# A change to a kernel

A Trainium2 kernel in Tile for eight cores. Each change is traced through the code before it is run; then its result is given, and at the end why.

## The inputs

From the reference program:

~~~python
kernel_name = 'mk_xattn_seq_d2_seqx_r8_557a71'
~~~

The reference program's inputs, by name, type and shape, before any split over the cores:

~~~text
x: bfloat16 [2, 512, 160]
ctx_2048: bfloat16 [2, 154, 256]
fside_S_0: bfloat16 [512]
L0_xattn_W_q: bfloat16 [160, 160]
L0_xattn_W_k: bfloat16 [256, 160]
L0_xattn_W_v: bfloat16 [256, 160]
L0_xattn_W_k_ip: bfloat16 [256, 160]
L0_xattn_W_v_ip: bfloat16 [256, 160]
L0_xattn_W_out: bfloat16 [160, 160]
L0_xattn_b_out: bfloat16 [160]
L1_xattn_a1_wq: bfloat16 [160, 1280]
L1_xattn_a1_wk: bfloat16 [160, 1280]
L1_xattn_a1_wv: bfloat16 [160, 1280]
L1_xattn_a1_wo: bfloat16 [1280, 160]
L1_xattn_a1_bo: bfloat16 [160]
L1_xattn_a2_wq: bfloat16 [160, 1280]
L1_xattn_a2_wk: bfloat16 [256, 1280]
L1_xattn_a2_wv: bfloat16 [256, 1280]
L1_xattn_a2_wo: bfloat16 [1280, 160]
L1_xattn_a2_bo: bfloat16 [160]
L1_xattn_ff_w1: bfloat16 [160, 1280]
L1_xattn_ff_b1: bfloat16 [1280]
L1_xattn_ff_w2: bfloat16 [640, 160]
L1_xattn_ff_b2: bfloat16 [160]
L1_xattn_ln1_g: bfloat16 [160]
L1_xattn_ln1_b: bfloat16 [160]
L1_xattn_ln2_g: bfloat16 [160]
L1_xattn_ln2_b: bfloat16 [160]
L1_xattn_ln3_g: bfloat16 [160]
L1_xattn_ln3_b: bfloat16 [160]
~~~

## The kernel

This version passes the check below. Parts that the changes do not touch are left out, as marked.

~~~python
import math
import concourse.bass as bass
from concourse import mybir
BF = mybir.dt.bfloat16
F32 = mybir.dt.float32
ACTF = mybir.ActivationFunctionType
ALU = mybir.AluOpType
AX = mybir.AxisListType
GROUPS = [list(range(8))]
SHIFT = 30.0
DEN_LIMIT = 1e28
WARM0 = 2
WARM1 = 1
HEAT0 = (0, 0, 3)
HEAT2 = 1
HEAT = (1, 2, 3, 1, 2, 3)
def input_shard_spec():
    grp = ("core_b", "hbm")
    return {
        "x": ("core_a", grp, None),
        "ctx_2048": ("core_a", None, None),
        "fside_S_0": (grp,),
        "L1_xattn_a1_wq": (None, grp),
        "L1_xattn_a1_wk": (None, grp),
        "L1_xattn_a1_wv": (None, grp),
        "L1_xattn_a1_wo": (grp, None),
    }
class Kernel:
    def __init__(self, tc, ins, outs, pool, psum):
        self.tc, self.nc, self.ins, self.out = tc, tc.nc, ins, outs[0]
        self.pool, self.psum = pool, psum
        self.run_pool = None
        self.t = {}
    def sb(self, name, shape, dtype=BF):
        t = (self.run_pool or self.pool).tile(list(shape), dtype, name=name)
        self.t[name] = t
        return t
    def big(self, dtype=F32):
        n = 1024 if dtype == F32 else 2048
        return self.psum.tile([128, n], dtype, name="big", tag="big", bufs=2)
    def sm(self, dtype=F32):
        n = 512 if dtype == F32 else 1024
        return self.psum.tile([128, n], dtype, name="sm", tag="sm", bufs=2)
    def pre(self, dtype=F32):
        n = 512 if dtype == F32 else 1024
        return self.psum.tile([128, n], dtype, name="pre", tag="pre", bufs=1)
    def warm(self, n, src):
        ps = self.pre()
        for _ in range(n):
            self.nc.tensor.matmul(ps[:], self.t["fill"][:, 0:128], src, start=True, stop=True)
    def acc(self):
        return self.psum.tile([128, 512], F32, name="acc", tag="acc", bufs=1)
    def acopy(self, out, in_):
        self.nc.scalar.copy(out, in_)
    def vcopy(self, out, in_):
        self.nc.vector.tensor_copy(out=out, in_=in_)
    def gcopy(self, out, in_):
        self.nc.gpsimd.tensor_copy(out=out, in_=in_)
    def rsqrt(self, out, in_, scale, half_ln, eps=None):
        kw = {} if eps is None else dict(bias=eps)
        self.nc.scalar.activation(out=out, in_=in_, func=ACTF.Ln, scale=scale, **kw)
        self.nc.scalar.activation(out=out, in_=out, func=ACTF.Exp, scale=-0.5, bias=half_ln)
    def load(self):
        nc, sb = self.nc, self.sb
        I = lambda n: self.ins[n]
        L0 = lambda n: self.ins["L0_xattn_" + n]
        L1 = lambda n: self.ins["L1_xattn_" + n]
        k80 = lambda ap: ap.rearrange("(p k) n -> p k n", p=80)
        e128 = lambda ap: ap.rearrange("(p k) n -> p k n", p=128)
        k128 = lambda ap: ap.rearrange("(k p) n -> p k n", p=128)
        def ld(eng, name, shape, src):
            t = sb(name, shape)
            eng.dma_start(out=t[:], in_=src)
        sp, act, g = nc.sync, nc.scalar, nc.gpsimd
        ld(sp, "x", [128, 160], I("x")[0])
        ld(act, "ctx", [77, 2, 256], I("ctx_2048")[0].rearrange("(k p) e -> p k e", p=77))
        ld(sp, "W_q", [80, 2, 160], k80(L0("W_q")[:, :]))
        ld(act, "W_k", [128, 2, 160], e128(L0("W_k")[:, :]))
        ld(sp, "W_k_ip", [128, 2, 160], e128(L0("W_k_ip")[:, :]))
        ld(sp, "W_v", [128, 2, 160], e128(L0("W_v")[:, :]))
        nc.scalar.preload_act_table_set("natural_log_exp_and_others")
        ld(sp, "W_v_ip", [128, 2, 160], e128(L0("W_v_ip")[:, :]))
        ld(sp, "W_out", [80, 2, 160], k80(L0("W_out")[:, :]))
        for nm in ("wq", "wk"):
            t = sb("a1_" + nm, [80, 2, 384])
            sp.dma_start(out=t[:, :, 0:320], in_=k80(L1("a1_" + nm)[:, :]))
        ld(sp, "a1_wv", [80, 2, 320], k80(L1("a1_wv")[:, :]))
        ld(sp, "a2_wk", [128, 2, 1280], e128(L1("a2_wk")[:, :]))
        ld(sp, "a2_wv", [128, 2, 1280], e128(L1("a2_wv")[:, :]))
        t = sb("a1_wo", [128, 3, 160])
        sp.dma_start(out=t[:, 0:2, :], in_=k128(L1("a1_wo")[0:256, :]))
        nc.vector.memset(t[64:128, 2, :], 0.0)
        sp.dma_start(out=t[0:64, 2, :], in_=L1("a1_wo")[256:320, :])
        ld(sp, "a2_wq", [80, 2, 1280], k80(L1("a2_wq")[:, :]))
        ld(sp, "a2_wo", [128, 10, 160], k128(L1("a2_wo")[:, :]))
        t = sb("ff_w1", [81, 2, 1280])
        sp.dma_start(out=t[0:80], in_=k80(L1("ff_w1")[:, :]))
        sp.dma_start(out=t[80:81, 1, :], in_=L1("ff_b1")[:].unsqueeze(0))
        ld(sp, "ff_w2", [128, 5, 160], L1("ff_w2")[:, :].rearrange("(p m) n -> p m n", p=128))
    def load_small(self, part):
        nc, sb, t, g = self.nc, self.sb, self.t, self.nc.gpsimd
        L1 = lambda n: self.ins["L1_xattn_" + n]
        row = lambda ap: ap[:].unsqueeze(0)
        if part == 0:
            mask = sb("mask", [128, 1])
            g.dma_start(out=mask[:], in_=self.ins["fside_S_0"][:].unsqueeze(1))
            brow = sb("brow", [1, 4, 160])
            g.dma_start(out=brow[:, 0, :], in_=row(self.ins["L0_xattn_b_out"]))
        names = ("ln1",) if part == 0 else ("ln2", "ln3")
        for nm in names:
            gain = sb(nm + "_g", [128, 160])
            g.dma_start(out=gain[:], in_=L1(nm + "_g")[:].unsqueeze(0).broadcast_to([128, 160]))
            shift = sb(nm + "_b", [1, 160])
            g.dma_start(out=shift[:], in_=row(L1(nm + "_b")))
        if part == 1:
            for k, nm in enumerate(("a1_bo", "a2_bo", "ff_b2")):
                g.dma_start(out=t["brow"][:, k + 1, :], in_=row(L1(nm)))
    def band(self, name, shape, width, base, pattern):
        g = self.nc.gpsimd
        t = self.sb(name, shape)
        g.memset(t[:], 1.0)
        neg = [[-a, n] for a, n in pattern]
        g.affine_select(out=t[:], in_=t[:], compare_op=ALU.is_ge, fill=0.0, base=base, pattern=pattern,
                        channel_multiplier=1)
        g.affine_select(out=t[:], in_=t[:], compare_op=ALU.is_ge, fill=0.0, base=width - 1 - base, pattern=neg,
                        channel_multiplier=-1)
        return t
    def consts(self):
        nc, sb, g, v = self.nc, self.sb, self.nc.gpsimd, self.nc.vector
        fill = sb("fill", [128, 512])
        v.memset(fill[:], 0.0)
        self.pe4 = nc.tensor.partition_id() & 4
        self.warm(WARM0, fill[:])
        ones = sb("ones", [128, 128])
        v.memset(ones[:], 1.0)
        t = sb("VXA", [128, 20, 13])
        v.memset(t[:, :, 8:9], 1.0)
        zoz = sb("zoz", [1, 384])
        v.memset(zoz[:], 0.0)
        v.memset(zoz[:, 128:256], 1.0)
        zrow = sb("zrow", [1, 320])
        v.memset(zrow[:], 0.0)
        self.eps = sb("eps", [128, 1], F32)
        v.memset(self.eps[:], 1e-5)
        self.half_ln = sb("half_ln", [128, 1], F32)
        v.memset(self.half_ln[:], 10 * math.log(2.0))
        self.shift = sb("shift", [128, 1], F32)
        v.memset(self.shift[:], -SHIFT)
        ident = sb("ident", [128, 128])
        g.memset(ident[:], 0.0)
        g.affine_select(out=ident[:], in_=ident[:], compare_op=ALU.not_equal, fill=1.0, base=0,
                        pattern=[[-1, 128]], channel_multiplier=1)
        hm = self.band("hm", [128, 16], 8, 0, [[-8, 16]])
        jm = sb("jm", [128, 4], F32)
        v.tensor_reduce(out=jm[:], in_=hm[:].rearrange("p (g j) -> p j g", j=4), axis=AX.X, op=ALU.add)
        qm4 = sb("qm4", [128, 1], F32)
        v.tensor_reduce(out=qm4[:], in_=hm[:, 0::5], axis=AX.X, op=ALU.add)
        self.dve4 = v.partition_id() & 4
        self.band("b32", [128, 4], 32, 0, [[-32, 4]])
        self.band("b22", [128, 4], 22, 0, [[-32, 4]])
        self.band("m80", [80, 20], 4, 0, [[-4, 20]])
        self.band("b26", [128, 4], 26, 0, [[-32, 4]])
    def casts(self):
        sb = self.sb
        self.maskf = sb("maskf", [128, 1], F32)
        self.gcopy(self.maskf[:], self.t["mask"][:])
    def consts_late(self):
        sb, g = self.sb, self.nc.gpsimd
        t = sb("V2A", [128, 20, 65])
        g.memset(t[:, :, 64:65], 1.0)
        t = sb("V2B", [128, 5, 4, 65])
        self.gcopy(t[:, :, :, 64:65], self.t["b26"][:].unsqueeze(1).unsqueeze(3).broadcast_to([128, 5, 4, 1]))
        sb("KT2", [128, 10, 160])
        t = sb("V1", [128, 4, 5, 65])
        g.memset(t[:, :, :, 64:65], 1.0)
        t = sb("halves", [128, 128])
        for h in range(2):
            self.gcopy(t[:, 64 * h:64 * h + 64].rearrange("p (a b) -> p a b", b=4),
                       self.t["ident"][:].rearrange("p (a h b) -> p h a b", h=2, b=4)[:, h])
        t = sb("a2a_in", [128, 8, 160])
        g.memset(t[:], 0.0)
        t = sb("O1", [128, 4, 6, 64])
        g.memset(t[:, :, 5, :], 0.0)
        t = sb("nT3", [81, 2, 128])
        g.memset(t[:], 1.0)
        for nm in ("a1_wq", "a1_wk"):
            self.gcopy(self.t[nm][:, :, 320:384], self.t[nm][:, :, 256:320])
        self.load_small(1)
    def consts_safe(self):
        sb, g = self.sb, self.nc.gpsimd
        hot = sb("hot", [128, 20])
        g.memset(hot[:], 0.0)
        g.affine_select(out=hot[:], in_=hot[:], compare_op=ALU.not_equal, fill=1.0, base=0, pattern=[[-1, 20]],
                        channel_multiplier=1)
        def fold(name, shape, src):
            o = sb(name, shape, F32)
            self.nc.vector.tensor_reduce(out=o[:], in_=src, axis=AX.X, op=ALU.add)
            return o
        def rows(name, shape, src, n):
            o = sb(name, shape)
            self.gcopy(o[:], src.unsqueeze(n).broadcast_to(shape))
        fold("blk4", [128, 4], hot[:].rearrange("p (a i) -> p i a", i=4))
        rows("sel4", [128, 5, 128], fold("grp4", [128, 5], hot[:].rearrange("p (a i) -> p a i", i=4))[:], 2)
        h8 = hot[:, 0:16].rearrange("p (a i j) -> p a j i", i=4, j=2)
        lo = fold("grp8", [128, 2, 2], h8)
        sel8 = sb("sel8", [128, 3, 2, 128])
        self.gcopy(sel8[:, 0:2], lo[:].unsqueeze(3).broadcast_to([128, 2, 2, 128]))
        hi = fold("grp2", [128, 2], hot[:, 16:20].rearrange("p (i j) -> p j i", j=2))
        self.gcopy(sel8[:, 2], hi[:].unsqueeze(2).broadcast_to([128, 2, 128]))
        b8 = sb("b8", [128, 4, 2], F32)
        h2 = hot[:].rearrange("p (a j) -> p a j", j=2)
        for i in range(4):
            self.nc.vector.tensor_reduce(out=b8[:, i, :], in_=h2[:, i::4, :].rearrange("p a j -> p j a"), axis=AX.X,
                                         op=ALU.add)
        fold("blk8", [128, 4], b8[:])
        selB = sb("selB", [128, 5, 4, 32])
        g.memset(selB[:], 0.0)
        g.affine_select(out=selB[:, 0:4], in_=selB[:, 0:4], compare_op=ALU.not_equal, fill=1.0, base=0,
                        pattern=[[-1, 4], [-4, 4], [0, 32]], channel_multiplier=1)
        g.affine_select(out=selB[:, 4], in_=selB[:, 4], compare_op=ALU.not_equal, fill=1.0, base=-16,
                        pattern=[[-1, 4], [0, 32]], channel_multiplier=1)
        selB2 = sb("selB2", [128, 5, 4, 32])
        g.memset(selB2[:], 0.0)
        g.affine_select(out=selB2[:], in_=selB2[:], compare_op=ALU.not_equal, fill=1.0, base=0,
                        pattern=[[-4, 5], [-1, 4], [0, 32]], channel_multiplier=1)
        mrow = sb("mrow", [128, 128])
        g.memset(mrow[:], 0.0)
    def prep0(self):
        nc, sb, t = self.nc, self.sb, self.t
        mm = nc.tensor.matmul
        ident = t["ident"]
        pt = self.sm(BF)
        for k in range(2):
            nc.tensor.transpose(pt[0:80, 128 * k:128 * k + 128], t["x"][:, k::2], ident[:])
        xT = sb("xT", [80, 2, 128])
        self.vcopy(xT[:].rearrange("p a b -> p (a b)"), pt[0:80, 0:256])
        ps = self.sm()
        for e in range(2):
            o = ps[:, 164 * e:164 * e + 164]
            c0 = t["ctx"][:, 0, e::2]
            c1 = t["ctx"][:, 1, e::2]
            mm(o[:, 4:81], c0, ident[0:77, 0:77], start=True, stop=True)
            mm(o[:, 81:154], c1, ident[0:77, 0:73], start=True, stop=True)
            mm(o[:, 0:4], c1, ident[0:77, 73:77], start=True, stop=True)
            mm(o[:, 154:164], c1, ident[0:77, 63:73], start=True, stop=True)
        cT = sb("ctxT", [128, 2, 164])
        self.acopy(cT[:].rearrange("p e c -> p (e c)"), ps[:, 0:328])
        sq = sb("sq", [128, 2, 4])
        psQ = self.big()
        for kc in range(2):
            mm(psQ[:, 0:128], t["W_q"][:, kc, 0:128], xT[:, kc, :], start=kc == 0, stop=kc == 1)
        self.idle(WARM1)
        KT = sb("KT", [128, 2, 164])
        psK = self.big()
        for o, w, a, b in ((0, "W_k", 4, 164), (160, "W_k_ip", 0, 4)):
            for kc in range(2):
                mm(psK[:, o:o + b - a], t[w][:, kc, 0:128], cT[:, kc, a:b], start=kc == 0, stop=kc == 1)
        self.acopy(KT[:, 0, :], psK[:, 0:164])
        QM = sb("QM", [128, 4, 128])
        QM4 = sb("QM4", [128, 128])
        QX = sb("QX", [32, 4, 128])
        bq = lambda ps, P, n: ps[0:P, 0:128].unsqueeze(1).broadcast_to([P, n, 128])
        bj = lambda P, n: t["jm"][0:P, 0:n].unsqueeze(2).broadcast_to([P, n, 128])
        nc.vector.tensor_tensor(out=QM[:], in0=bq(psQ, 128, 4), in1=bj(128, 4), op=ALU.mult)
        nc.vector.tensor_tensor(out=sq[:], in0=cT[:, :, 0:4], in1=cT[:, :, 0:4], op=ALU.mult)
        self.gram()
        def last_heads():
            ps4 = self.acc()
            for kc in range(2):
                for j in range(4):
                    mm(ps4[32 * j:32 * j + 32, 0:128], t["W_q"][:, kc, 128:160], xT[:, kc, :], start=kc == 0, stop=kc == 1)
            for o, w, a, b in ((128, "W_k", 4, 164), (288, "W_k_ip", 0, 4)):
                for kc in range(2):
                    for j in range(4):
                        mm(ps4[32 * j:32 * j + 32, o:o + b - a], t[w][:, kc, 128:160], cT[:, kc, a:b],
                           start=kc == 0, stop=kc == 1)
            self.vcopy(KT[:, 1, :], ps4[:, 128:292])
            nc.vector.tensor_scalar(out=QM4[:], in0=ps4[:, 0:128], scalar1=t["qm4"][:], scalar2=None, op0=ALU.mult)
            nc.vector.tensor_tensor(out=QX[:], in0=bq(ps4, 32, 4), in1=bj(32, 4), op=ALU.mult)
            for nm, c in (("KI", 0), ("KI4", 1)):
                o = sb(nm, [128, 4, 4])
                nc.gpsimd.tensor_tensor(out=o[:], in0=KT[:, c, 160:164].unsqueeze(1).broadcast_to([128, 4, 4]),
                                        in1=t["b32"][:].unsqueeze(2).broadcast_to([128, 4, 4]), op=ALU.mult)
        self.last_heads = last_heads
        self.rest = lambda: (self.gram_rest(), self.gram_evac())
    def persistent(self, f):
        run_pool, self.run_pool = self.run_pool, None
        f()
        self.run_pool = run_pool
    def gram(self):
        nc, sb, t = self.nc, self.sb, self.t
        mm = nc.tensor.matmul
        cT = t["ctxT"]
        self.psG = ps = self.pre()
        for kc in range(2):
            mm(ps[:, 0:164], cT[:, kc, 4:132], cT[:, kc, :], start=kc == 0, stop=kc == 1)
    def gram_rest(self):
        nc, t, ps = self.nc, self.t, self.psG
        mm, cT = nc.tensor.matmul, t["ctxT"]
        for kc in range(2):
            for j in range(4):
                mm(ps[32 * j:32 * j + 32, 164:328], cT[:, kc, 132:164], cT[:, kc, :], start=kc == 0, stop=kc == 1)
        for kc in range(2):
            mm(ps[:, 328:332], t["ones"][:], t["sq"][:, kc, :], start=kc == 0, stop=kc == 1)
    def gram_evac(self):
        nc, sb, t, ps = self.nc, self.sb, self.t, self.psG
        inv = sb("inv", [128, 4], F32)
        nc.vector.tensor_scalar(out=inv[:], in0=ps[:, 328:332], scalar1=1e-24, scalar2=None, op0=ALU.max)
        G = sb("G", [128, 2, 164])
        self.vcopy(G[:].rearrange("p a b -> p (a b)"), ps[:, 0:328])
        t["GA"] = G[:, 0, 4:164]
        GX = sb("GX", [128, 4, 128])
        nc.gpsimd.tensor_tensor(out=GX[:], in0=G[:, 1, 4:132].unsqueeze(1).broadcast_to([128, 4, 128]),
                                in1=t["b22"][:].unsqueeze(2).broadcast_to([128, 4, 128]), op=ALU.mult)
        GY = sb("GY", [128, 4, 32])
        nc.gpsimd.tensor_tensor(out=GY[:], in0=G[:, 1, 132:164].unsqueeze(1).broadcast_to([128, 4, 32]),
                                in1=t["b22"][:].unsqueeze(2).broadcast_to([128, 4, 32]), op=ALU.mult)
    def values0(self):
        nc, sb, t = self.nc, self.sb, self.t
        mm = nc.tensor.matmul
        cT = t["ctxT"]
        ps = self.pre()
        for kc in range(2):
            mm(ps[:, 0:160], cT[:, kc, 4:132], t["W_v"][:, kc, :], start=kc == 0, stop=kc == 1)
        for kc in range(2):
            for j in range(4):
                mm(ps[32 * j:32 * j + 32, 160:320], cT[:, kc, 132:164], t["W_v"][:, kc, :], start=kc == 0, stop=kc == 1)
        for k in range(2):
            for kc in range(2):
                mm(ps[0:80, 320 + 4 * k:324 + 4 * k], t["W_v_ip"][:, kc, k::2], cT[:, kc, 0:4],
                   start=kc == 0, stop=kc == 1)
        return ps
    def values0_evac(self, ps):
        nc, sb, t, g = self.nc, self.sb, self.t, self.nc.gpsimd
        inv, G = t["inv"], t["G"]
        VXA = t["VXA"]
        vb = sb("vb", [128, 168])
        self.vcopy(vb[:, 0:160], ps[:, 160:320])
        self.vcopy(vb[0:80, 160:168], ps[0:80, 320:328])
        self.vcopy(VXA[:, :, 0:8], ps[:, 0:160].rearrange("p (h d) -> p h d", d=8))
    def values0_late(self):
        nc, sb, t, g = self.nc, self.sb, self.t, self.nc.gpsimd
        inv, G, VXA, vb = t["inv"], t["G"], t["VXA"], t["vb"]
        VXB = sb("VXB", [128, 4, 4, 13])
        VX4 = sb("VX4", [128, 4, 13])
        tipB = sb("tipB", [128, 4])
        nc.vector.tensor_tensor(out=tipB[:], in0=G[:, 1, 0:4], in1=inv[:], op=ALU.mult)
        nc.vector.tensor_tensor(out=VXA[:, :, 9:13], in0=G[:, 0, 0:4].unsqueeze(1).broadcast_to([128, 20, 4]),
                                in1=inv[:].unsqueeze(1).broadcast_to([128, 20, 4]), op=ALU.mult)
        b22 = t["b22"]
        bm = lambda n: b22[:].unsqueeze(2).unsqueeze(3).broadcast_to([128, 4, 4, n])
        b4 = lambda n: b22[:].unsqueeze(2).broadcast_to([128, 4, n])
        v = vb[:, 0:160].rearrange("p (g j d) -> p g j d", j=4, d=8)
        self.gcopy(VXB[:, :, :, 8:9], bm(1))
        self.gcopy(VX4[:, :, 8:9], b4(1))
        g.tensor_tensor(out=VX4[:, :, 0:8], in0=v[:, 4], in1=b4(8), op=ALU.mult)
        g.tensor_tensor(out=VXB[:, :, :, 0:8], in0=v[:, 0:4], in1=bm(8), op=ALU.mult)
        g.tensor_tensor(out=VX4[:, :, 9:13], in0=tipB[:].unsqueeze(1).broadcast_to([128, 4, 4]), in1=b4(4), op=ALU.mult)
        for j in range(4):
            self.gcopy(VXB[:, :, j, 9:13], VX4[:, :, 9:13])
        vd = sb("vd", [80, 2, 20, 4])
        for k in range(2):
            g.tensor_tensor(out=vd[:, k], in0=vb[0:80, 160 + 4 * k:164 + 4 * k].unsqueeze(1).broadcast_to([80, 20, 4]),
                            in1=t["m80"][:].unsqueeze(2).broadcast_to([80, 20, 4]), op=ALU.mult)
    def ip_out(self):
        nc, sb, t = self.nc, self.sb, self.t
        ps = self.pre()
        for k in range(2):
            nc.tensor.matmul(ps[0:80, 0:160], t["vd"][:, k].rearrange("p h n -> p (h n)"), t["W_out"][:, k, :],
                             start=k == 0, stop=k == 1)
        VW = sb("VW", [80, 160])
        self.late = lambda: self.vcopy(VW[:], ps[0:80, 0:160])
    def prep2(self):
        nc, t = self.nc, self.t
        mm = nc.tensor.matmul
        cT = t["ctxT"]
        KT2 = t["KT2"]
        for q in range(4):
            ps = self.bg_tile()
            pr = range(3 * q, min(10, 3 * q + 3))
            for n, p in enumerate(pr):
                for kc in range(2):
                    mm(ps[:, 160 * n:160 * n + 160], t["a2_wk"][:, kc, 128 * p:128 * p + 128], cT[:, kc, 0:160],
                       start=kc == 0, stop=kc == 1)
            yield
            self.bg_copy(KT2[:, 3 * q:3 * q + len(pr), :].rearrange("p a b -> p (a b)"), ps[:, 0:160 * len(pr)])
            yield
        for c0, n in ((0, 512), (512, 512), (1024, 256)):
            ps = self.bg_tile()
            for kc in range(2):
                mm(ps[:, 0:n], cT[:, kc, 0:128], t["a2_wv"][:, kc, c0:c0 + n], start=kc == 0, stop=kc == 1)
            yield
            self.bg_copy(t["V2A"][:, c0 // 64:(c0 + n) // 64, 0:64], ps[:, 0:n].rearrange("p (h d) -> p h d", d=64))
            yield
            ps = self.bg_tile()
            for kc in range(2):
                for j in range(4):
                    mm(ps[32 * j:32 * j + 32, 0:n], cT[:, kc, 128:160], t["a2_wv"][:, kc, c0:c0 + n],
                       start=kc == 0, stop=kc == 1)
            yield
            i0, ni = c0 // 256, n // 256
            nc.vector.tensor_tensor(out=t["V2B"][:, i0:i0 + ni, :, 0:64],
                                    in0=ps[:, 0:n].rearrange("p (i k d) -> p i k d", k=4, d=64),
                                    in1=t["b26"][:].unsqueeze(1).unsqueeze(3).broadcast_to([128, ni, 4, 64]), op=ALU.mult)
            yield
    def bg(self, n, copy=None, tile=None):
        if self.fast:
            self.bg_copy = copy or self.vcopy
            self.bg_tile = tile or self.pre
            for _ in range(n):
                next(self.background, None)
    def heat(self, n, ps):
        if self.fast:
            for _ in range(n):
                self.nc.tensor.matmul(ps[:, 0:512], self.t["fill"][:, 0:128], self.t["fill"][:], start=True, stop=True)
    def idle(self, n, src=None):
        if self.fast:
            self.warm(n, self.t["fill"][:] if src is None else src)
    def max_to_rows(self):
        ps = self.sm(BF)
        self.nc.tensor.transpose(ps[:, 0:128], self.t["mrow"][:], self.t["ident"][:])
        mT = self.run_pool.tile([128, 128], BF, name="mT", tag="mT", bufs=1)
        self.vcopy(mT[:], ps[:, 0:128])
        return mT
    def max_blocks(self, mT, mask):
        o = self.run_pool.tile([128, 512], BF, name="mblk", tag="mblk", bufs=1)
        self.nc.vector.tensor_tensor(out=o[:].rearrange("p (i r) -> p i r", i=4),
                                     in0=mT[:].unsqueeze(1).broadcast_to([128, 4, 128]),
                                     in1=self.t[mask][:].unsqueeze(2).broadcast_to([128, 4, 128]), op=ALU.mult)
        return o
    def layer_norm_T(self, ps, k, out, heat=0, fill=None):
        nc, sb = self.nc, self.sb
        st = sb(f"st{k}", [128, 6], F32)
        nc.vector.bn_stats(out=st[:], in_=ps)
        mv = sb(f"mv{k}", [128, 2], F32)
        nc.vector.bn_aggr(out=mv[:], in_=st[:])
        rs = sb(f"rs{k}", [128, 1], F32)
        self.rsqrt(rs[:], mv[:, 1:2], 1.0, 0.0, eps=self.eps[:])
        xc = sb(f"xc{k}", [128, 160], F32)
        nc.vector.scalar_tensor_tensor(out=xc[:], in0=ps, scalar=mv[:, 0:1], in1=self.t[f"ln{k + 1}_g"][:],
                                       op0=ALU.subtract, op1=ALU.mult)
        self.split_hi(ps, k)
        if fill and k == 0:
            fill()
        xh = sb(f"xh{k}", [128, 160])
        nc.vector.tensor_scalar(out=xh[:], in0=xc[:], scalar1=rs[:], scalar2=None, op0=ALU.mult)
        if fill and k == 2:
            fill()
        if k < 2:
            self.res = self.split_lo(ps, k)
        if k == 2:
            pt = self.sm()
            o = [pt[0:80, 0:128], pt[0:80, 128:256]]
            for kc in range(2):
                nc.tensor.matmul(pt[0:80, 0:256], self.t["ln3_b"][:, kc::2], self.t["zoz"][:, 128 - 128 * kc:384 - 128 * kc],
                                 start=kc == 0, stop=False)
        else:
            o = [self.sm()[0:80, 0:128] for _ in range(2)]
            for kc in range(2):
                nc.tensor.matmul(o[kc], self.t[f"ln{k + 1}_b"][:, kc::2], self.t["ones"][0:1, :], start=True, stop=False)
        if k == 1:
            self.bg(1, tile=self.pre)
            self.bg(1, self.acopy)
            self.bg(1, tile=self.big)
        self.heat(heat, self.big() if k else self.pre())
        for kc in range(2):
            nc.tensor.matmul(o[kc], xh[:, kc::2], self.t["halves" if k == 2 else "ident"][:], start=False, stop=kc == 1 or k < 2)
        if k == 2:
            self.vcopy(out[0:80].rearrange("p a b -> p (a b)"), pt[0:80, 0:256])
        else:
            self.vcopy(out[0:80, 0, :], o[0])
            self.acopy(out[0:80, 1, :], o[1])
            if k == 1:
                self.bg(1)
    def split_hi(self, ps, k):
        self.acopy(self.sb(f"hi{k}", [128, 160])[:], ps)
    def split_lo(self, ps, k):
        hi = self.t[f"hi{k}"]
        lo = self.sb(f"lo{k}", [128, 160])
        self.nc.vector.tensor_tensor(out=lo[:], in0=ps, in1=hi[:], op=ALU.subtract)
        return hi, lo
    def open_residual(self, res, bias, rows="ident"):
        mm = self.nc.tensor.matmul
        o = self.acc()[:, 0:160]
        for n, r in enumerate(res):
            mm(o, self.t[rows][:], r[:], start=n == 0, stop=False)
        mm(o, self.t["ones"][0:1, :], self.t["brow"][:, bias, :], start=False, stop=False)
        return o
    def head_sums(self, o, n, A, B, B4, ra, rb, rb4):
        mm = self.nc.tensor.matmul
        ov = o[:, 0:20 * n].rearrange("p (g j d) -> p g j d", j=4, d=n)
        for h in range(20):
            mm(ov[:, h // 4, h % 4, :], A[:, h, :], ra[:, h, :], start=h == 0, stop=False)
        for j in range(4):
            mm(ov[:, 0:4, j, :], B[:, j, :], rb[:, 0:4, j, :], start=False, stop=False)
        mm(ov[:, 4, :, :], B4[:], rb4[:], start=False, stop=True)
    def layer0(self, safe):
        nc, sb, t = self.nc, self.sb, self.t
        mm = nc.tensor.matmul
        scale = 8 ** -0.5
        flat = lambda a: a.rearrange("p a b -> p (a b)")
        def kt(h, a, b):
            if h < 16:
                return t["KT"][32 * (h // 4):32 * (h // 4) + 32, 0, a:b]
            return t["KT"][32 * (h - 16):32 * (h - 16) + 32, 1, a:b]
        def qm(h):
            r = slice(32 * (h // 4), 32 * (h // 4) + 32)
            return t["QM"][r, h % 4, :] if h < 16 else t["QM4"][32 * (h - 16):32 * (h - 16) + 32, :]
        if safe:
            for j in range(5):
                hs = range(j, 16, 4) if j < 4 else range(16, 20)
                qb = (self.big(), self.big())
                for g, h in enumerate(hs):
                    mm(qb[g // 2][:, 512 * (g % 2):512 * (g % 2) + 150], qm(h), kt(h, 0, 150), start=True, stop=True)
                for k in range(2):
                    o = t["mrow"][:, j + 8 * k:j + 8 * k + 5:4] if j < 4 else t["mrow"][:, 16 + 2 * k:18 + 2 * k]
                    nc.vector.tensor_reduce(out=o, in_=qb[k][:].rearrange("p (g c) -> p g c", g=2)[:, :, 0:150],
                                            axis=AX.X, op=ALU.max, negate=True)
            mT = self.max_to_rows()
            mB = self.max_blocks(mT, "blk4")
        EA = sb("EA", [128, 20, 128])
        EB = sb("EB", [128, 4, 128])
        EB4 = sb("EB4", [128, 128])
        ekw = dict(func=ACTF.Exp, scale=scale)
        def scores_a(o, g):
            r = slice(32 * g, 32 * g + 32) if g < 4 else slice(0, 32)
            mm(o, t["KT"][r, g // 4, 0:128], flat(t["QM"][r] if g < 4 else t["QX"][:]), start=True, stop=not safe)
            if safe:
                mm(o, t["sel4"][:, g, :], mB[:], start=False, stop=True)
        def scores_b(o, hs, sel):
            for g, h in enumerate(hs):
                mm(o[32 * g:32 * g + 32, :], kt(h, 128, 160), qm(h), start=True, stop=not safe)
            if safe:
                mm(o, t["selB"][:, sel].rearrange("p a b -> p (a b)"), mT[:], start=False, stop=True)
        SA = [self.big(), self.big()]
        for g in range(4):
            scores_a(SA[g // 2][:, 512 * (g % 2):512 * (g % 2) + 512], g)
            if g == 1 and not safe:
                self.persistent(self.rest)
        nc.scalar.activation(out=flat(EA[:, 0:8, :]), in_=SA[0][:], **ekw)
        SB = self.sm()
        self.heat(HEAT0[0], SB)
        for j in range(4):
            scores_b(SB[:, 128 * j:128 * j + 128], range(j, 16, 4), j)
        nc.scalar.activation(out=flat(EB[:]), in_=SB[:, 0:512], **ekw)
        nc.scalar.activation(out=flat(EA[:, 8:16, :]), in_=SA[1][:], **ekw)
        if not safe:
            self.rsqrt(t["inv"][:], t["inv"][:], 2.0 ** 20, self.half_ln[:])
            self.persistent(self.last_heads)
            psV = self.values0()
            self.persistent(lambda: self.values0_evac(psV))
        GA = t["GA"]
        U0 = self.big()
        def gram_a(o, k):
            mm(o, GA[:, 0:128], flat(EA[:, 4 * k:4 * k + 4, :]), start=True, stop=False)
        def gram_b(o, k):
            mm(o, t["GX"][:, k, :], flat(EB[:]), start=False, stop=True)
        for k in range(2):
            gram_a(U0[:, 512 * k:512 * k + 512], k)
        for k in range(2):
            gram_b(U0[:, 512 * k:512 * k + 512], k)
        S4 = self.sm()
        scores_a(S4[:], 4)
        nc.scalar.activation(out=flat(EA[:, 16:20, :]), in_=S4[:], **ekw)
        S4B = self.acc()
        scores_b(S4B[:, 0:128], range(16, 20), 4)
        nc.scalar.activation(out=EB4[:], in_=S4B[:, 0:128], **ekw)
        WA = sb("WA", [128, 20, 128])
        WB = sb("WB", [128, 4, 128])
        WB4 = sb("WB4", [128, 128])
        nc.vector.tensor_tensor(out=flat(WA[:, 0:8, :]), in0=U0[:], in1=flat(EA[:, 0:8, :]), op=ALU.mult)
        if not safe:
            self.persistent(self.values0_late)
        U2, U3 = self.big()[:, 0:512], self.pre()[:]
        for k, u in ((2, U2), (3, U3)):
            gram_a(u, k)
            gram_b(u, k)
        UX = sb("UX", [128, 512])
        self.acopy(UX[:], U3)
        nc.vector.tensor_tensor(out=flat(WA[:, 8:12, :]), in0=U2, in1=flat(EA[:, 8:12, :]), op=ALU.mult)
        nc.vector.tensor_tensor(out=flat(WA[:, 12:16, :]), in0=UX[:], in1=flat(EA[:, 12:16, :]), op=ALU.mult)
        ps = self.sm()
        ea = flat(EA[:, 16:20, :])
        mm(ps[:], GA[:, 0:128], ea, start=True, stop=False)
        for j in range(4):
            mm(ps[:, 128 * j:128 * j + 128], t["GX"][:, j, :], EB4[:], start=False, stop=j == 3)
        U4 = sb("U4", [128, 512])
        self.acopy(U4[:], ps[:])
        nc.vector.tensor_tensor(out=flat(WA[:, 16:20, :]), in0=U4[:], in1=ea, op=ALU.mult)
        psB, psB4 = self.sm(), self.pre()
        gy = flat(t["GY"][:])
        mm(psB[:], gy, flat(EB[:]), start=True, stop=False)
        mm(psB4[:, 0:128], gy, EB4[:], start=True, stop=False)
        for g in range(4):
            mm(psB[32 * g:32 * g + 32, :], GA[:, 128:160], flat(EA[:, 4 * g:4 * g + 4, :]), start=False, stop=True)
        for j in range(4):
            mm(psB4[32 * j:32 * j + 32, 0:128], GA[:, 128:160], EA[:, 16 + j, :], start=False, stop=True)
        psR = self.sm()
        self.head_sums(psR, 13, EA, EB, EB4, t["VXA"], t["VXB"], t["VX4"])
        UB = sb("UB", [128, 512])
        self.acopy(UB[:], psB[:])
        nc.vector.tensor_tensor(out=WB4[:], in0=psB4[:, 0:128], in1=EB4[:], op=ALU.mult)
        nc.vector.tensor_tensor(out=flat(WB[:]), in0=UB[:], in1=flat(EB[:]), op=ALU.mult)
        R = sb("R", [128, 20, 13], F32)
        self.acopy(R[:].rearrange("p h d -> p (h d)"), psR[:, 0:260])
        ones = t["ones"][:, 0:20].unsqueeze(2)
        b22 = t["b22"][:].unsqueeze(2)
        psN = self.sm()
        self.heat(HEAT0[1], psN)
        self.head_sums(psN, 1, WA, WB, WB4, ones, b22.unsqueeze(2).broadcast_to([128, 4, 4, 1]), b22)
        for j in range(4):
            mm(S4B[:, 128:192].rearrange("p (g j n) -> p g j n", j=4, n=4)[:, :, j, :], t["QM"][:, j, :], t["KI"][:],
               start=True, stop=True)
        mm(S4B[:, 192:208], t["QM4"][:], flat(t["KI4"][:]), start=True, stop=True)
        ipsc = sb("ipsc", [128, 80], F32)
# ... lines 616 to 636 left out
        for kc in range(2):
            nc.tensor.transpose(pt[0:80, 128 * kc:128 * kc + 128], text[:, kc::2], t["ident"][:])
        tT = sb("tT", [80, 2, 128])
        self.acopy(tT[:].rearrange("p a b -> p (a b)"), pt[0:80, 0:256])
        if not safe:
            self.persistent(self.ip_out)
        self.heat(HEAT0[2], self.sm())
        for kc in range(2):
            mm(x1, tT[:, kc, :], t["W_out"][:, kc, :], start=False, stop=False)
        self.bg(1, tile=self.sm)
        self.heat(HEAT[0], self.big())
        sem = sb("sem", [128, 80], F32)
        nc.vector.tensor_tensor(out=v4(sem), in0=R[:, :, 9:13], in1=b4(rn), op=ALU.mult)
# ... lines 650 to 667 left out
        pt = self.sm(BF)
        nc.tensor.transpose(pt[0:80, 0:128], pp[:], t["ident"][:])
        pT = sb("pT", [80, 128])
        self.vcopy(pT[:], pt[0:80, 0:128])
        mm(x1, pT[:], t["VW"][:], start=False, stop=True)
        return x1
    def attn1(self, safe, x1):
        nc, sb, t, tc = self.nc, self.sb, self.t, self.tc
        mm = nc.tensor.matmul
        nT = sb("nT1", [80, 2, 128])
        self.layer_norm_T(x1, 0, nT, HEAT[1], lambda: (
# ... lines 679 to 690 left out
        KT = sb("KT1", [128, 3, 512])
        QT = sb("QT1", [128, 3, 512])
        V1 = t["V1"]
        def project_q(p, cp, ps=None, a=0, b=4):
            ps = ps or self.sm()
            e = every[:, bass.ds(self.pe4 + a, b - a), :]
            for kc in range(2):
                mm(ps[:, 0:128 * (b - a)].rearrange("p (s r) -> p s r", s=b - a), t["a1_wq"][:, kc, 128 * p:128 * p + 128],
                   e[:, :, 128 * kc:128 * kc + 128], start=kc == 0, stop=kc == 1)
            cp(QT[:, p, 128 * a:128 * b], ps[:, 0:128 * (b - a)])
        def project_k(p, a=0, b=4, cp=self.vcopy):
            ps = self.sm()
            e = every[:, bass.ds(self.pe4 + a, b - a), :]
            for kc in range(2):
                mm(ps[:, 0:128 * (b - a)].rearrange("p (s r) -> p s r", s=b - a), t["a1_wk"][:, kc, 128 * p:128 * p + 128],
                   e[:, :, 128 * kc:128 * kc + 128], start=kc == 0, stop=kc == 1)
            cp(KT[:, p, 128 * a:128 * b], ps[:, 0:128 * (b - a)])
        def project(p):
            project_q(p, self.vcopy)
            project_k(p)
        def values(c):
            ps = self.acc() if c % 2 else self.pre()
            e1 = every[:, bass.ds(self.pe4 + c, 1), :].rearrange("p a f -> p (a f)")
            for kc in range(2):
                mm(ps[:, 0:320], e1[:, 128 * kc:128 * kc + 128], t["a1_wv"][:, kc, :], start=kc == 0, stop=kc == 1)
            self.vcopy(V1[:, c, :, 0:64], ps[:, 0:320].rearrange("p (h d) -> p h d", d=64))
# ... lines 717 to 728 left out
        def sub_max(o, h, r0=0, n=4):
            if safe:
                mm(o, t["sel4"][:, h, :], mB[:, 128 * r0:128 * r0 + 128 * n], start=False, stop=True)
# ... lines 732 to 736 left out
        def scores(p, c):
            ps = self.big()
            for j in range(2):
                r = slice(64 * j, 64 * j + 64)
                mm(ps[:, 512 * j:512 * j + 512], KT[r, p, 128 * c:128 * c + 128], QT[r, p, :],
                   start=True, stop=not safe)
                sub_max(ps[:, 512 * j:512 * j + 512], 2 * p + j)
            nc.scalar.activation(out=E1[:, p, c].rearrange("p j r -> p (j r)"), in_=ps[:], **ekw)
        def scores_last(rh):
            ps = self.big()
            for c in range(4):
                r = slice(64 * (c % 2), 64 * (c % 2) + 64)
                o = ps[:, 512 * (c % 2) + 256 * (c // 2):512 * (c % 2) + 256 * (c // 2) + 256]
                mm(o, KT[r, 2, 128 * c:128 * c + 128], QT[r, 2, 256 * rh:256 * rh + 256], start=True, stop=not safe)
                sub_max(o, 4, 2 * rh, 2)
            nc.scalar.activation(out=E4[:, rh].rearrange("p a b r -> p (a b r)"), in_=ps[:], **ekw)
        def pv(h, e, r0, n, ps=None):
            ps = ps or self.sm()
            for rt in range(n):
                for c in range(4):
                    mm(ps[:, 65 * rt:65 * rt + 65], e(c, r0 + rt), V1[:, c, h, :], start=c == 0, stop=c == 3)
            o = ps[:, 0:65 * n].rearrange("p (r d) -> p r d", d=65)
            rc = self.recs[:, 20 + 4 * h + r0:20 + 4 * h + r0 + n]
            nc.vector.reciprocal(out=rc, in_=o[:, :, 64])
            return lambda: nc.vector.tensor_tensor(out=O1[:, r0:r0 + n, h, :], in0=o[:, :, 0:64],
                                                   in1=rc.unsqueeze(2).broadcast_to([128, n, 64]), op=ALU.mult)
        def flip(p, r0, n, cp, pt=None):
            pt = pt or self.sm(BF)
            for rt in range(n):
                nc.tensor.transpose(pt[:, 128 * rt:128 * rt + 128],
                                    O1[:, r0 + rt, 2 * p:2 * p + 2, :].rearrange("p h d -> p (h d)"), t["ident"][:])
            cp(O1T[:, p, 128 * r0:128 * r0 + 128 * n], pt[:, 0:128 * n])
        def out_proj(ps, q, p):
            for k in range(2):
                rt = 2 * q + k
                mm(ps[:, 160 * k:160 * k + 160], O1T[:, p, 128 * rt:128 * rt + 128], t["a1_wo"][:, p, :],
                   start=k == 0 and p == 0, stop=k == 1 and p == 2)
# ... lines 774 to 807 left out
        W = [self.acc(), self.big()[:, 0:512]]
# ... lines 809 to 821 left out
        with tc.collective(replica_groups=GROUPS, shared_outs=[a2a_out[:]], sems=1) as cc:
# ... lines 823 to 827 left out
            self.bg(2, tile=self.sm)
            self.idle(HEAT[3])
            cc.wait_inc(recv, inc, acquire=[a2a_out[:]])
        for s in range(4):
# ... lines 832 to 834 left out
    def attn2(self, safe, x2):
        nc, sb, t = self.nc, self.sb, self.t
        mm = nc.tensor.matmul
        nT = sb("nT2", [80, 2, 128])
        self.layer_norm_T(x2, 1, nT, HEAT[4])
        x3 = self.open_residual(self.res, 2)
        QT = sb("QT2", [128, 10, 128])
        KT, V2A, V2B = t["KT2"], t["V2A"], t["V2B"]
        def queries(q):
            ps = self.sm() if q % 2 or not q else self.pre()
            for n in range(2):
                p = 2 * q + n
                for kc in range(2):
                    mm(ps[:, 128 * n:128 * n + 128], t["a2_wq"][:, kc, 128 * p:128 * p + 128], nT[:, kc, :],
                       start=kc == 0, stop=kc == 1)
            (self.vcopy if q % 2 or q == 4 else self.acopy)(QT[:, 2 * q:2 * q + 2, :].rearrange("p a b -> p (a b)"), ps[:, 0:256])
# ... lines 851 to 863 left out
        EA = sb("EA2", [128, 2, 10, 128])
        EB = sb("EB2", [128, 5, 128])
        ekw = dict(func=ACTF.Exp, scale=0.125, **({} if safe else dict(bias=self.shift[:])))
        def scores_a(p0, n):
            ps = self.big()
            for p in range(p0, p0 + n):
                for j in range(2):
                    r = slice(64 * j, 64 * j + 64)
                    o = ps[:, 512 * j + 128 * (p - p0):512 * j + 128 * (p - p0) + 128]
                    mm(o, KT[r, p, 0:128], QT[r, p, :], start=not safe or p % 4 == 0, stop=not safe)
            if safe:
                for j in range(2):
                    mm(ps[:, 512 * j:512 * j + 128 * n], t["sel8"][:, p0 // 4, j, :], mB[:, 0:128 * n], start=False, stop=True)
            nc.scalar.activation(out=EA[:, :, p0:p0 + n, :].rearrange("p j i r -> p j (i r)"),
                                 in_=ps[:].rearrange("p (a b) -> p a b", a=2)[:, :, 0:128 * n], **ekw)
        def scores_b(b0, nb):
            ps = self.sm()
            for i in range(b0, b0 + nb):
                o = ps[:, 128 * (i - b0):128 * (i - b0) + 128]
                for k in range(4):
                    r = slice(64 * (k % 2), 64 * (k % 2) + 64)
                    mm(o[32 * k:32 * k + 32, :], KT[r, 2 * i + k // 2, 128:160], QT[r, 2 * i + k // 2, :],
                       start=True, stop=not safe)
                if safe:
                    mm(o, t["selB2"][:, i].rearrange("p a b -> p (a b)"), mT[:], start=False, stop=True)
            nc.scalar.activation(out=EB[:, b0:b0 + nb, :].rearrange("p i r -> p (i r)"), in_=ps[:, 0:128 * nb], **ekw)
# ... lines 890 to 903 left out
        def pv(i, ps):
            mm(ps[:, 0:260], EB[:, i, :], V2B[:, i].rearrange("p a b -> p (a b)"), start=True, stop=False)
            for k in range(4):
                h = 4 * i + k
                mm(ps[:, 65 * k:65 * k + 65], EA[:, h % 2, h // 2, :], V2A[:, h, :], start=False, stop=k == 3)
            o = ps[:, 0:260].rearrange("p (r d) -> p r d", d=65)
            rc = self.recs[:, 40 + 4 * i:44 + 4 * i]
            nc.vector.reciprocal(out=rc, in_=o[:, :, 64])
            nc.vector.tensor_tensor(out=O2[:, 4 * i:4 * i + 4, :], in0=o[:, :, 0:64],
                                    in1=rc.unsqueeze(2).broadcast_to([128, 4, 64]), op=ALU.mult)
        def flip(i0, n, tile, cp):
            for q in range(2 * n):
                nc.tensor.transpose(tile[:, 128 * q:128 * q + 128], O2f(i0 + q // 2, q % 2), t["ident"][:])
            cp(O2T[:, 2 * i0:2 * i0 + 2 * n, :].rearrange("p a b -> p (a b)"), tile[:, 0:256 * n])
        def out_proj(i0, n):
            for q in range(2 * i0, 2 * i0 + 2 * n):
                mm(x3, O2T[:, q, :], t["a2_wo"][:, q, :], start=False, stop=q == 9)
# ... lines 921 to 927 left out
        pv(2, self.sm())
        self.heat(HEAT2, self.sm())
        pv(3, self.big())
        flip(0, 2, self.pre(BF), self.acopy)
# ... lines 932 to 944 left out
    def ffn(self, x3, safe):
        nc, sb, t, tc = self.nc, self.sb, self.t, self.tc
        mm = nc.tensor.matmul
        nT = t["nT3"]
        self.layer_norm_T(x3, 2, nT, HEAT[5], None if safe else self.find_bad)
        def compute(arrived=None):
            h = []
            for m0, n in ((0, 2), (2, 2), (4, 1)):
                for part in (1, 0):
                    ps = (self.sm if m0 < 4 else self.pre)() if part else (self.big if m0 < 4 else self.sm)()
                    for m in range(m0, m0 + n):
                        for kc in range(2):
                            K = 80 + kc
# ... lines 958 to 986 left out
    def recs_good(self):
        nc, sb = self.nc, self.sb
        cl = sb("cl", [128, 80], F32)
        nc.vector.tensor_scalar(out=cl[:], in0=self.recs[:], scalar1=DEN_LIMIT, scalar2=1 / DEN_LIMIT,
                                op0=ALU.min, op1=ALU.max)
        good = sb("good", [128, 80])
        nc.vector.tensor_tensor(out=good[:], in0=cl[:], in1=self.recs[:], op=ALU.is_equal)
    def count_good(self):
        self.psC = self.pre()
        self.nc.tensor.matmul(self.psC[:, 0:80], self.t["ones"][:], self.t["good"][:], start=True, stop=True)
    def find_bad(self):
        nc, sb = self.nc, self.sb
        low = sb("low", [128, 1], F32)
        nc.vector.tensor_reduce(out=low[:], in_=self.psC[:, 0:80], axis=AX.X, op=ALU.min)
        bad = sb("bad", [128, 2])
        nc.vector.tensor_scalar(out=bad[:], in0=low[:].broadcast_to([128, 2]), scalar1=127.5, scalar2=None,
                                op0=ALU.is_lt)
# ... lines 1004 to 1011 left out
            def arrived():
                cc.wait_inc(recv, inc, acquire=[bads[:]])
                nc.vector.tensor_reduce(out=self.flag[:], in_=bads[:].rearrange("p a b -> p (a b)"), axis=AX.X,
                                        op=ALU.max)
            x4 = compute(arrived)
        return x4
    def run(self, safe):
        x1 = self.layer0(safe)
        x2 = self.attn1(safe, x1)
        x3 = self.attn2(safe, x2)
        self.ffn(x3, safe)
def kernel(tc, ins, outs):
    nc = tc.nc
    with tc.sbuf_pool(name="sbuf", bufs=1) as pool, tc.psum_pool(name="ps", bufs=1) as psum:
        k = Kernel(tc, ins, outs, pool, psum)
        k.recs = pool.tile([128, 80], F32, name="recs")
# ... lines 1028 to 1043 left out
~~~

## The check

Each version is built for the chip and then run in the instruction-level simulator with its race detector on. The run must end, and the outputs must be finite and agree with the reference within bounds. A version can fail by a data race, a semaphore race, a deadlock, NaN or inf, wrong values, a read of memory that it has not written, or a refusal by the build. The simulator fills memory that was never written with NaN and refuses most reads of bytes that still belong to an earlier tile. Tile gives a tile its slot at its first write; tiles of one tag take their slots in the order in which the code first writes them, while other ready work may be reordered; a deadlock over slots is found when the kernel is built. The race detector takes semaphore waits and drains, with what follows from them, as order. Queue order serves between TensorE's matmuls and transposes, except in the row-tile case below; on another engine it does not order a compute instruction's write after an earlier compute instruction's read, whatever the distance. It also counts as data races, when nothing orders them, two engines on one PSUM bank and 32-partition quadrant, reads included; two matmuls from different row tiles of one tiling mode into one bank and quadrant; and two Pool instructions in which different Q7 cores both read or both write the same 16 partitions, the cores being counted from each operand's start partition. A wait on an engine's compute instruction covers its earlier compute instructions. Most reads of SBUF or PSUM bytes last written under another tensor's name are refused, padding included.

## Change 1, to the kernel above

~~~diff
--- before.py
+++ after.py
@@ -47,7 +47,7 @@
     def warm(self, n, src):
         ps = self.pre()
         for _ in range(n):
-            self.nc.tensor.matmul(ps[:], self.t["fill"][:, 0:128], src, start=True, stop=True)
+            self.nc.tensor.matmul(ps[:, 0:src.shape[-1]], self.t["fill"][:, 0:128], src, start=True, stop=True)
     def acc(self):
         return self.psum.tile([128, 512], F32, name="acc", tag="acc", bufs=1)
     def acopy(self, out, in_):
@@ -264,6 +264,7 @@
         nc.vector.tensor_tensor(out=QM[:], in0=bq(psQ, 128, 4), in1=bj(128, 4), op=ALU.mult)
         nc.vector.tensor_tensor(out=sq[:], in0=cT[:, :, 0:4], in1=cT[:, :, 0:4], op=ALU.mult)
         self.gram()
+        self.idle(1, t["fill"][:, 0:256])
         def last_heads():
             ps4 = self.acc()
             for kc in range(2):
~~~

### Trace

1. The diff, hunk by hunk.
   - Hunk 1: `warm` writes `ps[:, 0:src.shape[-1]]` instead of `ps[:]`. It touches the PSUM tag `pre` (bufs=1, one 2 KiB bank) and the read-only tile `fill`.
   - Hunk 2: `prep0` gains `self.idle(1, t["fill"][:, 0:256])` right after `self.gram()`. That is one matmul into a new `pre` tile. No semaphore is written by hand.

2. Shapes for hunk 1. `consts` calls `self.warm(WARM0, fill[:])`, with `fill` [128, 512], so the width is 512 and the output is `ps[:, 0:512]`, the same bytes as before. `self.idle(WARM1)` passes `fill[:]`, again 512. The new call gives 256: output [128, 256], stationary [128, 128], moving [128, 256]. The output is 1 KiB of fp32 per partition, inside one bank, which is the limit the Trainium skill's PSUM page sets for a matmul output. Both operands are bf16 in SBUF and the output is PSUM, so every operand is legal for TensorE.

3. Source bytes. `fill` is written by `v.memset(fill[:], 0.0)` over all 512 columns in `consts`, before the earlier `warm` reads it. `self.t["fill"]` and `t["fill"]` are the same tile. Columns 256 to 511 of the new PSUM tile stay unwritten; does anything read them? `warm` keeps `ps` local and returns nothing, so no instruction reads that tile.

4. The slot. `gram` does `self.psG = ps = self.pre()` and writes `ps[:, 0:164]` with kc = 0 and 1. psG lives on: `gram_rest` writes columns 164:328 and 328:332, and `gram_evac` reads 328:332 and 0:328. Both are issued in `layer0`, at `if g == 1 and not safe: self.persistent(self.rest)`. The new tile, call it W, asks for the only `pre` slot while psG holds it. Its release depends on all of psG's accessors, including those later in the text.

5. Does this close a cycle? W's first write waits for psG's release, and so for `gram_rest` and `gram_evac`.
   - `gram_rest` needs `ctxT` (copied by ScalarE from an `sm` tile), `ones`, and `sq` (VectorE, from cT).
   - `gram_evac` needs psG and `b22`, and writes `inv`, `G`, `GX` and `GY`, whose names are separate from W.
   - None of these reads W, and none is a first write of a `pre` tile.

   W itself needs only `fill` and the slot, so the dependency graph has no cycle through W.

6. Could the TensorE queue itself close one, with W stuck ahead of `gram_rest`? That would follow if code order were fixed per engine. The stated rule is narrower: a tile gets its slot at its first write, first writes of one tag keep code order, and other ready work may be reordered. `gram_rest` writes a tile that already has its slot, so it is ready work and can be placed ahead of W. The order of `pre` first writes becomes psG, W, then the `values0` tile, which matches the code. The risk that remains is a block boundary between `prep0` and `layer0`. The call site is in `kernel`, partly left out, and is not guessed at.

7. Other tags on the way to `gram_rest`. `SA = [self.big(), self.big()]` follow psQ and psK in `big` (bufs=2). psQ is read by the QM product, psK by `acopy(KT[:, 0, :], ...)`. Both are freed without W. Scores for g = 0 and g = 1 use `KT` and `QM`, again free of W. The next `pre` user is `values0`, after `gram_evac`. It waits for W's single matmul to release, and W waits for nothing later than `gram_evac`.

8. Bits and bank. W's `start=True` clears the `has_written` bits of its whole bank. If it landed between the matmuls of `gram_rest`, psG's open sums would be spoiled. W gets the bank only after psG's release, which follows both reads in `gram_evac`, so it cannot land there. `values0` opens each group with its own `start=True`. VectorE's reads of psG and W's TensorE write on one bank are separated by that same release, so no bank collision arises.

9. Weighing. The riskiest new access is W's first write into the one-slot `pre` tag while psG is half used. It closes because `gram_rest` and `gram_evac` depend on nothing of W and may be scheduled first; the warming matmul then merely comes late. Values cannot change, as W is never read. The forecast is a pass. The chief alternative is a slot deadlock at build, should the scheduler be unable to place `gram_rest` before W.

Verdict before the run: it passes the check (chance of passing: 60 in 100).

### Result

The version deadlocked.

~~~text
concourse.bass_interp.DeadlockException: Deadlock detected!
Tile pre_244 (needed by I-245, InstMatmult from kernel.py::50) is waiting for a slot of tag 'pre' (without tag= or offset=, a tile's tag is its name) of pool 'ps' (bufs=1); all of that tag's slots are held by pre_241.
If the tiles on a line above must be live at the same time, raise bufs= for their tag or give some of them another tag.
Core 0, ins I-251, InstMatmult from kernel.py::528 deadlocked waiting for instruction I-245, InstMatmult from kernel.py::50 to start in instruction I-251
Core 0, ins I-252, InstMatmult from kernel.py::528 deadlocked waiting for instruction I-251, InstMatmult from kernel.py::528 to start in instruction I-252
Core 0, ins I-253, InstMatmult from kernel.py::303 deadlocked waiting for instruction I-252, InstMatmult from kernel.py::528 to start in instruction I-253
Core 0, ins I-254, InstMatmult from kernel.py::303 deadlocked waiting for instruction I-253, InstMatmult from kernel.py::303 to start in instruction I-254
Core 0, ins I-255, InstMatmult from kernel.py::303 deadlocked waiting for instruction I-254, InstMatmult from kernel.py::303 to start in instruction I-255
Core 0, ins I-257, InstMatmult from kernel.py::303 deadlocked waiting for instruction I-256, InstMatmult from kernels/tile_own_8a
~~~

## Trying a fix

The message says `pre_244`, first written by I-245 from `warm` (line 50), waits for the one `pre` slot, held by `pre_241`, the tile `psG` of `gram`. Behind I-245 in TensorE's queue stand I-251 and I-252 (line 528, the scores of g = 0 and 1), then I-253 onward at line 303, the matmuls of `gram_rest`. The slot is freed only after `gram_rest` has written `psG` and `gram_evac` has read it, so I-245 waits for instructions queued behind itself. Step 6 supposed that they could be placed ahead. The message is cut after I-257. The added `self.idle` after `self.gram()` set it off. A repair that leaves this warming matmul in its place must give it a slot that is free there: `acc`, first needed again in `last_heads`, keeps both its place and its width.

~~~diff
--- before.py
+++ after.py
@@ -265,5 +265,6 @@
         nc.vector.tensor_tensor(out=sq[:], in0=cT[:, :, 0:4], in1=cT[:, :, 0:4], op=ALU.mult)
         self.gram()
-        self.idle(1, t["fill"][:, 0:256])
+        if self.fast:
+            mm(self.acc()[:, 0:256], t["fill"][:, 0:128], t["fill"][:, 0:256], start=True, stop=True)
         def last_heads():
             ps4 = self.acc()
~~~

The matmul no longer asks for `pre`, so `gram_rest` can run behind it and `gram_evac` can free `psG`. The `acc` tile has no reader and is released by its own matmul, before `last_heads` writes the next one. PSUM stays at eight banks: four for `big`, two for `sm`, one each for `pre` and `acc`. The remaining risk is an earlier `acc` holder in the left-out lines of `kernel`, which is unlikely. Chance of passing: 93 in 100.

The patched version passed the check.

The run confirms that the build now orders every instruction and that the check passes; the patched version was not run on a chip. The patch cures the fault and keeps the warming matmul's place, its width of 256 and the slice in `warm`. That slice was not tested alone. The forecast's "unlikely" about the left-out lines of `kernel` was a guess; the pass shows no deadlock from an earlier `acc` holder.

## Why change 1 failed

The deciding rule is that a first write into a full one-slot tag must not stand, on one engine's queue, ahead of the matmuls that the slot's release needs. It comes from `bufs=1` in the code together with the TensorE order in the message. Before the change, `gram` was followed by no `pre` request until `values0`, which comes after `gram_evac`, so code order alone freed the slot in time.

On a chip. The build stops while the instructions are being ordered, so no program exists and nothing reaches a chip.

The trace in hindsight. Step 6 went wrong. It asked the right question, whether W sits on the TensorE queue ahead of `gram_rest`, and closed it with "so it is ready work and can be placed ahead of W". It took the order on TensorE to be free, while the message shows I-251 waiting for I-245 to start. Step 5's "no cycle through W" counted only data and slot dependencies and left out order on the engine; steps 7 and 9 inherit this.

The printed code showed the danger: `gram` leaves psG open, the new `pre` request stands between it and `self.persistent(self.rest)`, and both sides are TensorE matmuls. In the passing kernel `self.idle(WARM1)` comes before `gram`. The patched version leaves `pre` alone there and takes `acc`, which `last_heads` writes only later. Steps 2, 3, 4 and 8 hold: shapes, source bytes, psG's lifetime and bank separation. Step 9 did name the slot deadlock as the chief alternative. The block boundary of step 6 is not needed.

To carry over. When an added instruction makes the first write to a tile of a tag whose slots are all held, check that the release of the slot it waits for needs nothing behind it on the same engine's queue, whether directly or through a read on another engine. Where code order is fixed on that engine, as here on TensorE, the instructions behind it cannot be placed first.
